# A change to a kernel

A Trainium2 kernel in raw Bass. Each change is traced through the code before it is run; then its result is given, and at the end why.

## The inputs

From the reference program:

~~~python
kernel_name = 'mk_adj_resnorm_d2_adj_r2_9e34f1'
~~~

The reference program's inputs, by name, type and shape:

~~~text
x: float32 [4096, 256]
adj: float32 [4096, 4096]
L0_gnn_Wks: float32 [8, 256, 64]
L0_gnn_Wqs: float32 [8, 256, 64]
L0_gnn_Wvs: float32 [8, 256, 64]
L0_gnn_Wo: float32 [8, 64, 256]
L1_gnn_W_neigh: float32 [256, 256]
L1_gnn_b_neigh: float32 [256]
L1_gnn_W_self: float32 [256, 256]
L1_gnn_b_self: float32 [256]
~~~

## The kernel

This version passes the check below. Parts that the changes do not touch are left out, as marked.

~~~python
from contextlib import ExitStack
import concourse.bass as bass
from concourse import mybir
P = 128
CHUNK = 1024
SUB = 512
LN_EPS = 1e-5
DEG_EPS = 1e-5
MASK_VAL = 1e16
IDENTITY_BIAS = 0.01
LOWEST = -3.0e38
ALU = mybir.AluOpType
# ... lines 13 to 15 left out
F16 = mybir.dt.float16
def gnn_two_layers(nc, x, adj, Wks, Wqs, Wvs, Wo, W_neigh, b_neigh, W_self, b_self, out):
    N, D = x.shape
    H, _, KD = Wks.shape
    T = N // P
    DC = D // P
    NC = N // CHUNK
    NS = N // SUB
# ... lines 24 to 29 stand in the diff
        def sb(name, shape, dt):
            return ctx.enter_context(nc.sbuf_tensor(name, shape, dt))
        def sem(name):
            return ctx.enter_context(nc.semaphore(name))
        kstack = sb("kstack", [P, H, N], F16)
# ... lines 35 to 41 stand in the diff
        wreg = sb("wreg", [P, H, D], F32)
        x_tile = sb("x_tile", [P, D], F32)
        xT_tile = sb("xT_tile", [P, DC, P], F32)
        y_tile = sb("y_tile", [P, D], F32)
        head_parts = sb("head_parts", [P, 2, P], F32)
        head_out = sb("head_out", [P, P], F32)
        diag = sb("diag", [P, P], F32)
# ... lines 49 to 55 stand in the diff
        row_sum = sb("row_sum", [P, 1], F32)
        inv_sum = sb("inv_sum", [P, 1], F32)
        landing, addmask = mask[:, 0, :], mask[:, 1, :]
        x_all = prob[:, :, :].rearrange("p a n -> p (a n)").rearrange("p (t d) -> p t d", d=D)
        xT_all = mask
# ... lines 61 to 65 left out
        h32 = kflat[:, 0:2 * T * D].bitcast(F32).rearrange("p (t d) -> p t d", d=D)
        self_term = kflat[:, 2 * T * D:4 * T * D].bitcast(F32).rearrange("p (t d) -> p t d", d=D)
        hsplit = vflat[:, 0:2 * T * D].rearrange("p (t s d) -> p t s d", t=T, s=2)
# ... lines 69 to 71 left out
        def carve(first, *shape):
            n = 1
            for s in shape:
                n *= s
            v = pflat[:, first:first + n]
            return v if len(shape) == 1 else v.rearrange("p (a b) -> p a b", a=shape[0])
# ... lines 78 to 80 left out
        bias_sum = carve(2560, D)
        hT = carve(2816, DC, P)
        stats = carve(3072, T, 6)
        mean_var = carve(3264, T, 2)
        std_all = carve(3328, T)
        inv_std_all = carve(3360, T)
# ... lines 87 to 90 left out
        o_tile = [carve(5440 + i * D, D) for i in range(2)]
        deg = [carve(5952 + i, 1) for i in range(2)]
        inv_deg = [carve(5956 + i, 1) for i in range(2)]
        stats1 = [carve(5960 + 8 * i, 6) for i in range(2)]
        mean_var1 = [carve(5976 + 2 * i, 2) for i in range(2)]
        std1 = [carve(5980 + i, 1) for i in range(2)]
# ... lines 97 to 107 stand in the diff
        const_ready, const_step = sem("const_ready"), sem("const_step")
        xT_filled, xT_emptied = sem("xT_filled"), sem("xT_emptied")
        kv_filled, kv_hi, kv_lo = sem("kv_filled"), sem("kv_hi"), sem("kv_lo")
        scores_ready, masked_ready, neg_max_ready = (
            sem("scores_ready"), sem("masked_ready"), sem("neg_max_ready"))
        exp_ready, transposed = sem("exp_ready"), sem("transposed")
        hi_ready, lo_ready, av_done = sem("hi_ready"), sem("lo_ready"), sem("av_done")
        parts_ready, head_ready, projected, y_added = (
            sem("parts_ready"), sem("head_ready"), sem("projected"), sem("y_added"))
        sum_ready, inv_ready = sem("sum_ready"), sem("inv_ready")
# ... lines 118 to 129 stand in the diff
            sem("hT_made"), sem("hT_ready"), sem("self_made"), sem("self_ready"))
        adj16_ready, adjT_made, adjT_by_act, adjT_by_dve = (
            sem("adj16_ready"), sem("adjT_made"), sem("adjT_by_act"), sem("adjT_by_dve"))
        agg_done, agg_lo_ready, deg_ready, inv_deg_ready, h_neigh_ready = (
            sem("agg_done"), sem("agg_lo_ready"), sem("deg_ready"), sem("inv_deg_ready"),
            sem("h_neigh_ready"))
        hnT_made, hnT_ready, lin_done, z_step = (
            sem("hnT_made"), sem("hnT_ready"), sem("lin_done"), sem("z_step"))
        std1_ready, out_ready = sem("std1_ready"), sem("out_ready")
        adj_rows = adj.rearrange("(t p) m -> t p m", p=P)
        x_rows = x.rearrange("(t p) d -> t p d", p=P)
        scratch_rows = scratch.rearrange("(t p) d -> t p d", p=P)
        out_rows = out.rearrange("(t p) d -> t p d", p=P)
        block = ctx.enter_context(nc.Block())
        def wait_apart(eng, semaphore, value):
            eng.wait_ge(semaphore, value)
            eng.nop(nofuse=True)
        @block.sync
        def _(sp):
            sp.dma_start(x_all, x.rearrange("(t p) d -> p t d", p=P)).then_inc(x_loaded, 16)
            for c in range(DC):
# ... lines 151 to 154 left out
                sp.dma_start(wq[:, c], Wqs[:, c * P:(c + 1) * P, :].rearrange("h p k -> p h k")
                             ).then_inc(wq_loaded, 16)
            sp.dma_start(x_tile[:, :], x_rows[0]).then_inc(xtile_loaded, 16)
            sp.wait_ge(kv_filled, H * NS + T)
            sp.dma_start(landing, adj_rows[0]).then_inc(adj_loaded, 16)
# ... lines 160 to 185 stand in the diff
                    sp.dma_start(mask[:, i, :], adj_rows[2 * t2 + i + 2]).then_inc(adj1_loaded[i], 16)
                for i in range(2):
                    sp.wait_ge(out_ready, 2 * t2 + i + 1)
                    sp.dma_start(out_rows[2 * t2 + i], o_tile[i]).then_inc(out_stored[i], 16)
            for i in range(2):
                sp.wait_ge(out_ready, T - 2 + i + 1)
                sp.dma_start(out_rows[T - 2 + i], o_tile[i]).then_inc(out_stored[i], 16)
            for i in range(2):
                sp.wait_ge(out_stored[i], 16 * (T // 2))
        @block.gpsimd
        def _(pool):
            pool.memset(ident[:, :], 0.0).then_inc(const_step, 1)
            pool.wait_ge(const_step, 1)
            pool.affine_select(out=ident[:, :], in_=ident[:, :], compare_op=ALU.not_equal, fill=1.0,
                               base=0, pattern=[[-1, P]], channel_multiplier=1).then_inc(const_step, 1)
# ... lines 201 to 257 stand in the diff
                    pe.wait_ge(xT_emptied, n - 7)
                for b in range(BS):
                    blk = n * BS + b
                    mm = pe.transpose(banks[:, n % 8, b * P:(b + 1) * P],
# ... lines 262 to 277 left out
            for t in range(T):
                pe.wait_ge(kv_lo, n - 7)
                for c in range(DC):
                    mm = pe.matmul(banks[:, n % 8, :], xT_all[:, c, t * P:(t + 1) * P],
                                   wv[:, c].rearrange("p h k -> p (h k)"),
                                   start=(c == 0), stop=(c == DC - 1))
                mm.then_inc(kv_filled, 1)
                n += 1
            pe.wait_ge(kv_lo, n)
# ... lines 287 to 303 stand in the diff
            def scores(g, h, c, t):
                if c == 0 and h % HH == 0:
                    pe.wait_ge(q_lo_ready, 2 * t + h // HH + 1)
                if not (isinstance(g, int) and g == 0 and c < 2):
                    pe.wait_ge(masked_ready, g * NC + c - 1)
                for part, q in enumerate((q_hi, q_lo)):
                    for b in range(CHUNK // SUB):
                        mm = pe.matmul(score_ps[c % 2][:, b, :], q[:, h, :],
                                       kstack[:, h, c * CHUNK + b * SUB:c * CHUNK + (b + 1) * SUB],
                                       start=(part == 0), stop=(part == 1), skip_group_check=True)
                mm.then_inc(scores_ready, 1)
# ... lines 315 to 397 stand in the diff
                for c in range(DC):
                    for o in range(2):
                        mm = pe.transpose(banks[:, i, c * D + o * P:c * D + (o + 1) * P],
                                          w_raw[i][:, o, c * P:(c + 1) * P], ident[:, :])
                mm.then_inc(wT_made, 1)
# ... lines 403 to 438 left out
            def turn_neigh(t, i):
                pe.wait_ge(h_neigh_ready, t + 1)
                for c in range(DC):
                    mm = pe.transpose(banks[:, 6, c * P:(c + 1) * P], h_neigh[i][:, c * P:(c + 1) * P],
                                      ident[:, :])
                mm.then_inc(hnT_made, 1)
            def linear(t, i):
                pe.wait_ge(hnT_ready, t + 1)
                for c in range(DC):
                    mm = pe.matmul(banks[:, 7, 0:D], hnT[i][:, c, :], wT[1][:, c, :],
                                   start=(c == 0), stop=(c == DC - 1))
# ... lines 450 to 469 stand in the diff
                act.wait_ge(xT_filled, n + 1)
                blk = n * BS
                act.activation(xT_all[:, blk // T, (blk % T) * P:(blk % T + BS) * P], banks[:, n % 8, :],
                               ACT.Copy).then_inc(xT_emptied, 1)
# ... lines 474 to 480 left out
            for t in range(T):
                act.wait_ge(kv_filled, n + 1)
                act.activation(vstack[:, :, t, 0:KD], banks[:, n % 8, :].rearrange("p (h k) -> p h k", h=H),
                               ACT.Copy).then_inc(kv_hi, 1)
# ... lines 485 to 544 stand in the diff
                               ).then_inc(wT_ready, 1)
            act.wait_ge(eps_ready, 1)
            act.wait_ge(mv_ready, T)
            act.activation(std_all, mean_var[:, :, 1], ACT.Sqrt, bias=eps_col).then_inc(std_ready, 1)
# ... lines 549 to 562 left out
                               ).then_inc(adj16_ready, 1)
            def empty_adj(t, i, k):
                act.wait_ge(adjT_made, 4 * t + k + 1)
                if not (isinstance(t, int) and t < 2):
# ... lines 567 to 599 stand in the diff
            for h in range(H):
                for m in range(NS):
                    dve.wait_ge(kv_hi, n + 1)
                    low = kstack[KD:P, h, m * SUB:(m + 1) * SUB]
                    dve.tensor_tensor(low, banks[KD:P, n % 8, :], low, ALU.subtract).then_inc(kv_lo, 1)
                    n += 1
            for t in range(T):
                dve.wait_ge(kv_hi, n + 1)
                dve.tensor_tensor(vstack[:, :, t, KD:P], banks[:, n % 8, :].rearrange("p (h k) -> p h k", h=H),
                                  vstack[:, :, t, 0:KD], ALU.subtract).then_inc(kv_lo, 1)
                n += 1
# ... lines 611 to 618 stand in the diff
                    wait_apart(dve, mask_ready, t * NC + c + 1)
                wait_apart(dve, scores_ready, g * NC + c + 1)
                cols = slice(c * CHUNK, (c + 1) * CHUNK)
                dve.tensor_tensor_reduce(prob[:, h % 2, cols],
                                         score_ps[c % 2].rearrange("p b n -> p (b n)"), addmask[:, cols],
                                         1.0, LOWEST, ALU.add, ALU.max,
                                         chunk_max[:, h % 2, c:c + 1]).then_inc(masked_ready, 1)
            def max_of_row(g, h):
# ... lines 627 to 650 stand in the diff
            low_q(0, 1)
# ... lines 652 to 712 stand in the diff
                    dve.wait_ge(h_neigh_ready, t - 1)
                dve.tensor_scalar(deg[i], deg_raw[i], DEG_EPS, None, ALU.add).then_inc(inv_deg_ready, 1)
                dve.wait_ge(inv_deg_ready, 2 * t + 1)
                dve.reciprocal(inv_deg[i], deg[i]).then_inc(inv_deg_ready, 1)
            def empty_adj(t, i, k):
                dve.wait_ge(adjT_made, 4 * t + k + 1)
                if not (isinstance(t, int) and t < 2):
# ... lines 720 to 729 stand in the diff
                dve.scalar_tensor_tensor(out=z[i], in0=z[i], scalar=0.0, in1=h32[:, t, :],
                                         op0=ALU.max, op1=ALU.add).then_inc(z_step, 1)
                dve.wait_ge(z_step, 4 * t + 2)
# ... lines 733 to 758 stand in the diff
def kernel(**inputs):
    import numpy as _np
    import concourse.bacc as _bacc
# ... lines 762 to 776 left out
~~~

## The check

Each version is built for the chip and then run in the instruction-level simulator with its race detector on. The run must end, and the outputs must be finite and agree with the reference within bounds. A version can fail by a data race, a semaphore race, a deadlock, NaN or inf, wrong values, a read of memory that it has not written, or a refusal by the build. The simulator fills memory that was never written with NaN and refuses most reads of bytes that still belong to an earlier tile.

## Change 1, to the kernel above

~~~diff
--- before.py
+++ after.py
@@ -24,6 +24,8 @@
     BS = SUB // P
     SCALE = float(KD) ** -0.5
     HH = H // 2
+    NPT = 4
+    Q_HEADS = (3, 4, 7)
     assert 2 * KD == P and D == 2 * P and NC == 4 and NS == 8 and H == 8
     scratch = nc.dram_tensor("x_plus_attention", [N, D], F32, kind="Internal").ap()
     with ExitStack() as ctx:
@@ -35,7 +37,7 @@
         vstack = sb("vstack", [P, H, T, P], F16)
         prob = sb("prob", [P, 2, N], F32)
         mask = sb("mask", [P, 2, N], F32)
-        probT = sb("probT", [P, 2, BS, 2, P], F16)
+        probT = sb("probT", [P, NPT, BS, 2, P], F16)
         q_hi = sb("q_hi", [P, H, P], F16)
         q_lo = sb("q_lo", [P, H, P], F16)
         wq = sb("wq", [P, DC, H, KD], F32)
@@ -49,7 +51,6 @@
         diag_pos = sb("diag_pos", [P, P], F32)
         ident = sb("ident", [P, P], F32)
         not_ident = sb("not_ident", [P, P], F32)
-        ident16 = sb("ident16", [P, P], F16)
         chunk_max = sb("chunk_max", [P, 2, NC], F32)
         neg_max = sb("neg_max", [P, 2], F32)
         chunk_sum = sb("chunk_sum", [P, 2, NC], F32)
@@ -97,11 +98,19 @@
         inv_std1 = [carve(5984 + i, 1) for i in range(2)]
         eps_col = carve(5988, 1)
         deg_raw = [carve(5990 + i, 1) for i in range(2)]
+        ident16 = carve(6016, P // 2).bitcast(F16)
         banks = ctx.enter_context(nc.psum_tensor("banks", [P, 8, 512], F32))
         score_ps = [banks[:, 2 * i:2 * i + 2, :] for i in range(2)]
-        trans_ps = [banks[:, 4 + i, :] for i in range(2)]
-        av_ps = banks[:, 6, 0:2 * P]
-        misc_ps = banks[:, 7, :]
+        turn_ps = [banks[:, 4 + i, :] for i in range(3)]
+        av_ps = banks[:, 7, 0:2 * P]
+        def bank_of(h, use):
+            before = sum(q < h for q in Q_HEADS)
+            late = int(h in Q_HEADS)
+            place = {"project": 4, "queries": 7}.get(use)
+            if place is None:
+                place = use if use < 4 else use + 1 if use < 6 else use + 1 + late
+            return turn_ps[((NS + 1) * h + before + place) % 3]
+        assert (H * (NS + 1) + len(Q_HEADS)) % 3 == 0
         x_loaded, wkv_loaded, wq_loaded, wo_loaded = (
             sem("x_loaded"), sem("wkv_loaded"), sem("wq_loaded"), sem("wo_loaded"))
         xtile_loaded, adj_loaded, y_stored = sem("xtile_loaded"), sem("adj_loaded"), sem("y_stored")
@@ -118,12 +127,12 @@
         xT_made, xT_ready = sem("xT_made"), sem("xT_ready")
         q_made, q_hi_ready, q_lo_ready = sem("q_made"), sem("q_hi_ready"), sem("q_lo_ready")
         pool_step, mask_ready = sem("pool_step"), sem("mask_ready")
-        y_loaded, w1_loaded = sem("y_loaded"), sem("w1_loaded")
+        y_loaded, y_last_loaded, w1_loaded = sem("y_loaded"), sem("y_last_loaded"), sem("w1_loaded")
         adj1_loaded = [sem(f"adj1_loaded_{i}") for i in range(2)]
         out_stored = [sem(f"out_stored_{i}") for i in range(2)]
         stats_ready, mv_ready, std_ready, inv_std_ready, normed = (
             sem("stats_ready"), sem("mv_ready"), sem("std_ready"), sem("inv_std_ready"), sem("normed"))
-        eps_ready, bias_ready = sem("eps_ready"), sem("bias_ready")
+        eps_ready, bias_ready, ident16_ready = sem("eps_ready"), sem("bias_ready"), sem("ident16_ready")
         h_hi_ready, h_lo_ready = sem("h_hi_ready"), sem("h_lo_ready")
         wT_made, wT_ready = sem("wT_made"), sem("wT_ready")
         hT_made, hT_ready, self_made, self_ready = (
@@ -160,26 +169,38 @@
             for half in range(2):
                 sp.dma_start(wreg[half * KD:(half + 1) * KD], Wo.rearrange("h k o -> k h o")
                              ).then_inc(wo_loaded, 16)
-            with sp.Fori(0, T - 1) as t:
+            def next_tile(t):
                 sp.wait_ge(mask_ready, t * NC + NC)
                 sp.dma_start(landing, adj_rows[t + 1]).then_inc(adj_loaded, 16)
+            def store_tile(t):
+                sp.wait_ge(y_added, t * H + H)
+                sp.dma_start(scratch_rows[t], y_tile[:, :]).then_inc(y_stored, 16)
+            def next_x(t):
                 sp.wait_ge(y_added, t * H + 1)
                 sp.dma_start(x_tile[:, :], x_rows[t + 1]).then_inc(xtile_loaded, 16)
-                sp.wait_ge(y_added, t * H + H)
-                sp.dma_start(scratch_rows[t], y_tile[:, :]).then_inc(y_stored, 16)
-            sp.wait_ge(y_added, T * H)
-            sp.dma_start(scratch_rows[T - 1], y_tile[:, :]).then_inc(y_stored, 16)
-            sp.wait_ge(mask_ready, T * NC)
-            sp.wait_ge(masked_ready, T * H * NC)
-            for i in range(2):
-                sp.dma_start(mask[:, i, :], adj_rows[i]).then_inc(adj1_loaded[i], 16)
-            sp.wait_ge(av_done, T * H * NS)
-            sp.wait_ge(y_stored, 16 * T)
-            sp.dma_start(h32, scratch.rearrange("(t p) d -> p t d", p=P)).then_inc(y_loaded, 16)
+            next_tile(0)
+            next_x(0)
+            with sp.Fori(1, T - 1) as t:
+                next_tile(t)
+                store_tile(t - 1)
+                next_x(t)
+            store_tile(T - 2)
+            sp.wait_ge(transposed, (T * H - 1) * NS)
             for i, (w, b) in enumerate(((W_self, b_self), (W_neigh, b_neigh))):
                 sp.dma_start(w_raw[i], w.rearrange("(c p) f -> p c f", p=P)).then_inc(w1_loaded, 16)
                 sp.dma_start(bias_bc[i], b.rearrange("(a f) -> a f", a=1).broadcast_to([P, D])
                              ).then_inc(w1_loaded, 16)
+            sp.wait_ge(scores_ready, T * H * NC)
+            sp.wait_ge(y_stored, 16 * (T - 1))
+            sp.dma_start(h32[:, 0:T - 1, :], scratch[0:(T - 1) * P, :].rearrange("(t p) d -> p t d", p=P)
+                         ).then_inc(y_loaded, 16)
+            sp.wait_ge(mask_ready, T * NC)
+            sp.dma_start(mask[:, 0, :], adj_rows[0]).then_inc(adj1_loaded[0], 16)
+            store_tile(T - 1)
+            sp.wait_ge(y_stored, 16 * T)
+            sp.dma_start(h32[:, T - 1, :], scratch_rows[T - 1]).then_inc(y_last_loaded, 16)
+            sp.wait_ge(masked_ready, T * H * NC)
+            sp.dma_start(mask[:, 1, :], adj_rows[1]).then_inc(adj1_loaded[1], 16)
             with sp.Fori(0, T // 2 - 1) as t2:
                 for i in range(2):
                     sp.wait_ge(adj16_ready, 2 * t2 + i + 1)
@@ -201,57 +222,65 @@
             pool.wait_ge(const_step, 2)
             pool.tensor_scalar(not_ident[:, :], ident[:, :], -1.0, 1.0, ALU.mult, ALU.add
                                ).then_inc(const_ready, 1)
-            pool.tensor_copy(ident16[:, :], ident[:, :]).then_inc(const_ready, 1)
-            pool.wait_ge(const_ready, 2)
-            POOL_STEPS = 6
-            def prepare_mask(t):
-                wait_apart(pool, adj_loaded, 16 * t + 16)
-                base = POOL_STEPS * t
-                pool.tensor_scalar(landing, landing, -1.0, None, ALU.add).then_inc(pool_step, 1)
-                pool.wait_ge(pool_step, base + 1)
+            pool.wait_ge(const_ready, 1)
+            POOL_STEPS = NC + 5
+            def prepare_mask(t, c):
+                cols = slice(c * CHUNK, (c + 1) * CHUNK)
+                if c == 0:
+                    wait_apart(pool, adj_loaded, 16 * t + 16)
+                pool.tensor_scalar(landing[:, cols], landing[:, cols], -1.0, None, ALU.add
+                                   ).then_inc(pool_step, 1)
+            def mask_diagonal(t):
+                base = POOL_STEPS * t + NC
                 here = bass.ds(t * P, P)
+                pool.wait_ge(pool_step, base)
                 pool.tensor_copy(diag[:, :], mask[:, 0, here]).then_inc(pool_step, 1)
-                wait_apart(pool, pool_step, base + 2)
+                wait_apart(pool, pool_step, base + 1)
                 pool.tensor_scalar(diag_pos[:, :], diag[:, :], 0.0, IDENTITY_BIAS / MASK_VAL,
                                    ALU.max, ALU.add).then_inc(pool_step, 1)
-                pool.wait_ge(pool_step, base + 3)
+                pool.wait_ge(pool_step, base + 2)
                 pool.tensor_tensor(diag_pos[:, :], diag_pos[:, :], ident[:, :], ALU.mult
                                    ).then_inc(pool_step, 1)
                 pool.tensor_tensor(diag[:, :], diag[:, :], not_ident[:, :], ALU.mult
                                    ).then_inc(pool_step, 1)
-                wait_apart(pool, pool_step, base + 5)
+                wait_apart(pool, pool_step, base + 4)
                 pool.tensor_tensor(mask[:, 0, here], diag[:, :], diag_pos[:, :], ALU.add
                                    ).then_inc(pool_step, 1)
-                pool.wait_ge(pool_step, base + 6)
-            def write_mask(c):
+            def write_mask(t, c):
+                if c == 0:
+                    wait_apart(pool, pool_step, POOL_STEPS * (t + 1))
                 cols = slice(c * CHUNK, (c + 1) * CHUNK)
                 pool.tensor_scalar(addmask[:, cols], landing[:, cols], MASK_VAL, None, ALU.mult
                                    ).then_inc(mask_ready, 1)
             def sum_parts(g):
                 pool.wait_ge(parts_ready, g + 1)
-                pool.wait_ge(projected, g)
                 pool.tensor_tensor(head_out[:, :], head_parts[:, 0, :], head_parts[:, 1, :], ALU.add
                                    ).then_inc(head_ready, 1)
-            prepare_mask(0)
             for c in range(NC):
-                write_mask(c)
-            def tile(t, last):
+                prepare_mask(0, c)
+            mask_diagonal(0)
+            for c in range(NC):
+                write_mask(0, c)
+            def tile(t, first=False, last=False):
                 for h in range(H):
-                    if h == 2 and not last:
-                        prepare_mask(t + 1)
-                    if h == 7 and not last:
+                    if not (first and h == 0):
+                        sum_parts(t * H + h - 1)
+                    if h in range(1, 1 + NC) and not last:
+                        prepare_mask(t + 1, h - 1)
+                    if h == 5 and not last:
+                        mask_diagonal(t + 1)
+                    if h == 6 and not last:
                         for c in range(NC):
-                            wait_apart(pool, masked_ready, t * H * NC + 7 * NC + c + 1)
-                            write_mask(c)
-                    if h >= 1:
-                        sum_parts(t * H + h - 1)
-                sum_parts(t * H + H - 1)
-            with pool.Fori(0, T - 1) as t:
-                tile(t, False)
-            tile(T - 1, True)
+                            wait_apart(pool, masked_ready, (t * H + H - 1) * NC + c + 1)
+                            write_mask(t + 1, c)
+            tile(0, first=True)
+            with pool.Fori(1, T - 1) as t:
+                tile(t)
+            tile(T - 1, last=True)
+            sum_parts(T * H - 1)
         @block.tensor
         def _(pe):
-            pe.wait_ge(const_ready, 2)
+            pe.wait_ge(const_ready, 1)
             pe.wait_ge(x_loaded, 16)
             for n in range(DC * T // BS):
                 if n >= 8:
@@ -287,17 +316,18 @@
             pe.wait_ge(wq_loaded, 16 * DC)
             pe.wait_ge(wo_loaded, 32)
             def make_xT(t):
+                bank = bank_of(Q_HEADS[0], "queries")
                 pe.wait_ge(xtile_loaded, 16 * t + 16)
                 for c in range(DC):
-                    mm = pe.transpose(misc_ps[:, c * P:(c + 1) * P], x_tile[:, c * P:(c + 1) * P],
-                                      ident[:, :])
+                    mm = pe.transpose(bank[:, c * P:(c + 1) * P], x_tile[:, c * P:(c + 1) * P], ident[:, :])
                 mm.then_inc(xT_made, 1)
             def make_q(t, part):
+                bank = bank_of(Q_HEADS[1 + part], "queries")
                 pe.wait_ge(xT_ready, t + 1)
                 for j in range(HH):
-                    for half in range(2):
-                        for c in range(DC):
-                            mm = pe.matmul(misc_ps[half * KD:(half + 1) * KD, j * P:(j + 1) * P],
+                    for c in range(DC):
+                        for half in range(2):
+                            mm = pe.matmul(bank[half * KD:(half + 1) * KD, j * P:(j + 1) * P],
                                            wq[:, c, part * HH + j, :], xT_tile[:, c, :],
                                            start=(c == 0), stop=(c == DC - 1), skip_group_check=True)
                 mm.then_inc(q_made, 1)
@@ -315,83 +345,93 @@
             def turn(g, h, s):
                 if s % 2 == 0:
                     pe.wait_ge(exp_ready, g * NC + s // 2 + 1)
+                bank = bank_of(h, s)
                 for b in range(BS):
                     m = s * BS + b
-                    mm = pe.transpose(trans_ps[s % 2][:, b * P:(b + 1) * P],
-                                      prob[:, h % 2, m * P:(m + 1) * P], ident[:, :])
+                    mm = pe.transpose(bank[:, b * P:(b + 1) * P], prob[:, h % 2, m * P:(m + 1) * P],
+                                      ident[:, :])
                 mm.then_inc(transposed, 1)
             def values(g, h, s):
                 pe.wait_ge(lo_ready, g * NS + s + 1)
-                if s == 0 and h > 0:
-                    pe.wait_ge(parts_ready, g)
                 for b in range(BS):
                     m = s * BS + b
                     mm = pe.matmul(av_ps, vstack[:, h, m, :],
-                                   probT[:, s % 2, b].rearrange("p s q -> p (s q)"),
+                                   probT[:, s % NPT, b].rearrange("p s q -> p (s q)"),
                                    start=(m == 0), stop=(m == T - 1))
                 mm.then_inc(av_done, 1)
             def project(g, h):
                 pe.wait_ge(head_ready, g + 1)
-                mm = pe.matmul(misc_ps[:, 0:D], head_out[:, :], wreg[:, h, :], start=True, stop=True)
+                mm = pe.matmul(bank_of((h + 1) % H, "project")[:, 0:D], head_out[:, :], wreg[:, h, :],
+                               start=True, stop=True)
                 mm.then_inc(projected, 1)
             make_xT(0)
             make_q(0, 0)
-            pe.wait_ge(q_lo_ready, 1)
             make_q(0, 1)
             for c in range(NC):
                 scores(0, 0, c, 0)
-            def tile(t, last):
+            def tile(t, first=False, last=False):
                 for h in range(H):
                     g = t * H + h
                     ahead = not (last and h == H - 1)
                     nh, nt = (h + 1, t) if h < H - 1 else (0, t + 1)
+                    before = not (first and h == 0)
+                    ph = (h - 1) % H
+                    queries = h in Q_HEADS and not last
                     if ahead:
                         scores(g + 1, nh, 0, nt)
+                    if before and ph in Q_HEADS and not (last and h > 0):
+                        n = Q_HEADS.index(ph)
+                        if n == 0:
+                            pe.wait_ge(xT_ready, t + 2)
+                        else:
+                            pe.wait_ge(q_lo_ready, 2 * t + 2 + n if n == 1 else 2 * t + 2)
                     turn(g, h, 0)
-                    if h > 0:
-                        values(g - 1, h - 1, NS - 1)
+                    if before:
+                        values(g - 1, ph, 6)
+                    turn(g, h, 1)
+                    if before:
+                        values(g - 1, ph, 7)
                     if ahead:
                         scores(g + 1, nh, 1, nt)
-                    turn(g, h, 1)
+                    turn(g, h, 2)
+                    if before:
+                        pe.wait_ge(parts_ready, g)
+                    values(g, h, 0)
+                    turn(g, h, 3)
+                    values(g, h, 1)
                     if ahead:
                         scores(g + 1, nh, 2, nt)
-                    values(g, h, 0)
-                    turn(g, h, 2)
-                    values(g, h, 1)
-                    turn(g, h, 3)
+                    if before:
+                        project(g - 1, ph)
+                    pe.wait_ge(lo_ready, g * NS + 3)
+                    turn(g, h, 4)
+                    values(g, h, 2)
+                    pe.wait_ge(lo_ready, g * NS + 4)
+                    turn(g, h, 5)
+                    values(g, h, 3)
                     if ahead:
                         scores(g + 1, nh, 3, nt)
-                    values(g, h, 2)
-                    turn(g, h, 4)
-                    if h > 0:
-                        project(g - 1, h - 1)
-                    values(g, h, 3)
-                    turn(g, h, 5)
-                    if h == 3 and not last:
+                    if before:
                         pe.wait_ge(y_added, g)
-                        make_xT(t + 1)
-                    if h == 4 and not last:
-                        pe.wait_ge(y_added, g)
-                        make_q(t + 1, 0)
-                    if h == 7 and not last:
-                        pe.wait_ge(y_added, g)
-                        make_q(t + 1, 1)
+                    if queries:
+                        if h == Q_HEADS[0]:
+                            make_xT(t + 1)
+                        else:
+                            make_q(t + 1, Q_HEADS.index(h) - 1)
+                        pe.wait_ge(lo_ready, g * NS + 5)
+                    turn(g, h, 6)
                     values(g, h, 4)
-                    turn(g, h, 6)
+                    if queries:
+                        pe.wait_ge(lo_ready, g * NS + 6)
+                    turn(g, h, 7)
                     values(g, h, 5)
-                    turn(g, h, 7)
-                    values(g, h, 6)
-                    if h == 4 and not last:
-                        pe.wait_ge(q_lo_ready, 2 * t + 3)
-                    if h == 3 and not last:
-                        pe.wait_ge(xT_ready, t + 2)
-                values(t * H + H - 1, H - 1, NS - 1)
-                if not last:
-                    pe.wait_ge(q_lo_ready, 2 * t + 4)
-                project(t * H + H - 1, H - 1)
-            with pe.Fori(0, T - 1) as t:
-                tile(t, False)
-            tile(T - 1, True)
+            tile(0, first=True)
+            with pe.Fori(1, T - 1) as t:
+                tile(t)
+            tile(T - 1, last=True)
+            values(T * H - 1, H - 1, 6)
+            values(T * H - 1, H - 1, 7)
+            project(T * H - 1, H - 1)
             pe.wait_ge(y_added, T * H)
             pe.wait_ge(w1_loaded, 64)
             for i in range(2):
@@ -450,20 +490,30 @@
                 mm.then_inc(lin_done, 1)
             pe.wait_ge(self_ready, T)
             pe.wait_ge(h_lo_ready, T)
+            pe.wait_ge(ident16_ready, 1)
             for k in range(4):
                 turn_adj(0, 0, k)
-            def pair(t2, last):
+            def pair(t2, first=False, last=False):
                 for i in range(2):
                     t = 2 * t2 + i
+                    more = not (last and i == 1)
+                    before = not (first and i == 0)
                     for k in range(4):
-                        if not (last and i == 1):
+                        if more:
                             turn_adj(t + 1, 1 - i, k)
+                        if k == 0 and t2 != 0 if isinstance(t2, int) else k == 0:
+                            pe.wait_ge(h_neigh_ready, t - 1)
                         aggregate(t, i, k)
-                    turn_neigh(t, i)
-                    linear(t, i)
-            with pe.Fori(0, T // 2 - 1) as t2:
-                pair(t2, False)
-            pair(T // 2 - 1, True)
+                        if k == 0 and before:
+                            turn_neigh(t - 1, 1 - i)
+                        if k == 2 and before:
+                            linear(t - 1, 1 - i)
+            pair(0, first=True)
+            with pe.Fori(1, T // 2 - 1) as t2:
+                pair(t2)
+            pair(T // 2 - 1, last=True)
+            turn_neigh(T - 1, 1)
+            linear(T - 1, 1)
         @block.scalar
         def _(act):
             for n in range(DC * T // BS):
@@ -485,60 +535,59 @@
                 n += 1
             def copy_xT(t):
                 act.wait_ge(xT_made, t + 1)
-                act.activation(xT_tile[:, :, :].rearrange("p c q -> p (c q)"), misc_ps[:, 0:D], ACT.Copy
-                               ).then_inc(xT_ready, 1)
+                act.activation(xT_tile[:, :, :].rearrange("p c q -> p (c q)"),
+                               bank_of(Q_HEADS[0], "queries")[:, 0:D], ACT.Copy).then_inc(xT_ready, 1)
             def high_q(t, part):
                 act.wait_ge(q_made, 2 * t + part + 1)
-                act.activation(q_hi[:, part * HH:(part + 1) * HH, :].rearrange("p h q -> p (h q)"), misc_ps,
-                               ACT.Copy, scale=SCALE).then_inc(q_hi_ready, 1)
+                act.activation(q_hi[:, part * HH:(part + 1) * HH, :].rearrange("p h q -> p (h q)"),
+                               bank_of(Q_HEADS[1 + part], "queries"), ACT.Copy, scale=SCALE
+                               ).then_inc(q_hi_ready, 1)
             def exps(g, h, c):
                 if c == 0:
                     act.wait_ge(neg_max_ready, g + 1)
                 cols = prob[:, h % 2, c * CHUNK:(c + 1) * CHUNK]
                 act.activation(cols, cols, ACT.Exp, bias=neg_max[:, h % 2:h % 2 + 1],
                                accum_out=chunk_sum[:, h % 2, c:c + 1]).then_inc(exp_ready, 1)
-            def high(g, s):
+            def high(g, h, s):
                 act.wait_ge(transposed, g * NS + s + 1)
-                act.activation(probT[:, s % 2, :, 0, :], trans_ps[s % 2].rearrange("p (b q) -> p b q", b=BS),
+                act.activation(probT[:, s % NPT, :, 0, :], bank_of(h, s).rearrange("p (b q) -> p b q", b=BS),
                                ACT.Copy).then_inc(hi_ready, 1)
-            def take_parts(g, first):
+            def take_parts(g):
                 act.wait_ge(av_done, g * NS + NS)
-                if not first:
-                    act.wait_ge(head_ready, g)
                 act.activation(head_parts[:, :, :].rearrange("p s q -> p (s q)"), av_ps, ACT.Copy
                                ).then_inc(parts_ready, 1)
             copy_xT(0)
             high_q(0, 0)
             high_q(0, 1)
             exps(0, 0, 0)
-            def tile(t, last):
+            def tile(t, first=False, last=False):
                 for h in range(H):
                     g = t * H + h
                     exps(g, h, 1)
-                    high(g, 0)
-                    if h > 0:
-                        take_parts(g - 1, False)
-                    high(g, 1)
+                    high(g, h, 0)
+                    high(g, h, 1)
+                    if not (first and h == 0):
+                        take_parts(g - 1)
                     exps(g, h, 2)
-                    high(g, 2)
-                    high(g, 3)
+                    high(g, h, 2)
+                    high(g, h, 3)
                     exps(g, h, 3)
-                    high(g, 4)
-                    high(g, 5)
-                    if h == 3 and not last:
-                        copy_xT(t + 1)
-                    if h == 4 and not last:
-                        high_q(t + 1, 0)
-                    if h == 7 and not last:
-                        high_q(t + 1, 1)
+                    high(g, h, 4)
+                    high(g, h, 5)
+                    if h in Q_HEADS and not last:
+                        if h == Q_HEADS[0]:
+                            copy_xT(t + 1)
+                        else:
+                            high_q(t + 1, Q_HEADS.index(h) - 1)
+                    high(g, h, 6)
+                    high(g, h, 7)
                     if not (last and h == H - 1):
                         exps(g + 1, h + 1, 0)
-                    high(g, 6)
-                    high(g, 7)
-                take_parts(t * H + H - 1, False)
-            with act.Fori(0, T - 1) as t:
-                tile(t, False)
-            tile(T - 1, True)
+            tile(0, first=True)
+            with act.Fori(1, T - 1) as t:
+                tile(t)
+            tile(T - 1, last=True)
+            take_parts(T * H - 1)
             for i in range(2):
                 act.wait_ge(wT_made, i + 1)
                 act.activation(wT[i].rearrange("p c o -> p (c o)"), banks[:, i, :], ACT.Copy
@@ -567,33 +616,46 @@
                     act.wait_ge(agg_done, t - 1)
                 act.activation(adjT[i][:, 8 * k * P:8 * (k + 1) * P], banks[:, k, :].bitcast(F16), ACT.Copy
                                ).then_inc(adjT_by_act, 1)
-            def finish(t, i):
+            def scale_low(t, i):
                 act.wait_ge(agg_done, t + 1)
                 act.wait_ge(inv_deg_ready, 2 * t + 2)
                 act.activation(agg_lo[i], banks[:, 4 + i, D:2 * D], ACT.Copy, scale=inv_deg[i]
                                ).then_inc(agg_lo_ready, 1)
+            def copy_neigh(t, i):
                 act.wait_ge(hnT_made, t + 1)
                 act.activation(hnT[i].rearrange("p c q -> p (c q)"), banks[:, 6, 0:D], ACT.Copy
                                ).then_inc(hnT_ready, 1)
+            def deviation(t, i):
                 act.wait_ge(z_step, 4 * t + 4)
                 act.activation(std1[i], mean_var1[i][:, 1:2], ACT.Sqrt, bias=eps_col).then_inc(std1_ready, 1)
-            act.wait_ge(h_lo_ready, T)
             convert(0, 0, 0)
             empty_adj(0, 0, 0)
             empty_adj(0, 0, 2)
             convert(1, 1, 0)
-            def pair(t2, last):
+            def pair(t2, first=False, last=False):
                 for i in range(2):
                     t = 2 * t2 + i
-                    if not (last and i == 1):
+                    more = not (last and i == 1)
+                    before = not (first and i == 0)
+                    if before:
+                        scale_low(t - 1, 1 - i)
+                    if more:
                         empty_adj(t + 1, 1 - i, 0)
+                    if before:
+                        copy_neigh(t - 1, 1 - i)
+                    if more:
                         empty_adj(t + 1, 1 - i, 2)
                     if not last:
                         convert(t + 2, i, t2 + 1)
-                    finish(t, i)
-            with act.Fori(0, T // 2 - 1) as t2:
-                pair(t2, False)
-            pair(T // 2 - 1, True)
+                    if before:
+                        deviation(t - 1, 1 - i)
+            pair(0, first=True)
+            with act.Fori(1, T // 2 - 1) as t2:
+                pair(t2)
+            pair(T // 2 - 1, last=True)
+            scale_low(T - 1, 1)
+            copy_neigh(T - 1, 1)
+            deviation(T - 1, 1)
         @block.vector
         def _(dve):
             n = 0
@@ -611,8 +673,9 @@
             def low_q(t, part):
                 dve.wait_ge(q_hi_ready, 2 * t + part + 1)
                 heads = slice(part * HH, (part + 1) * HH)
-                dve.scalar_tensor_tensor(out=q_lo[:, heads, :].rearrange("p h q -> p (h q)"), in0=misc_ps,
-                                         scalar=SCALE, in1=q_hi[:, heads, :].rearrange("p h q -> p (h q)"),
+                dve.scalar_tensor_tensor(out=q_lo[:, heads, :].rearrange("p h q -> p (h q)"),
+                                         in0=bank_of(Q_HEADS[1 + part], "queries"), scalar=SCALE,
+                                         in1=q_hi[:, heads, :].rearrange("p h q -> p (h q)"),
                                          op0=ALU.mult, op1=ALU.subtract).then_inc(q_lo_ready, 1)
             def add_mask(g, h, c, t):
                 if h == 0:
@@ -627,24 +690,27 @@
                 dve.wait_ge(masked_ready, g * NC + NC)
                 dve.tensor_reduce(neg_max[:, h % 2:h % 2 + 1], chunk_max[:, h % 2, :], AX.X, ALU.max,
                                   negate=True).then_inc(neg_max_ready, 1)
-            def low(g, s):
+            def low(g, h, s):
                 dve.wait_ge(hi_ready, g * NS + s + 1)
-                dve.tensor_tensor(probT[:, s % 2, :, 1, :], trans_ps[s % 2].rearrange("p (b q) -> p b q", b=BS),
-                                  probT[:, s % 2, :, 0, :], ALU.subtract).then_inc(lo_ready, 1)
-            def invert_sum(g, h):
+                dve.tensor_tensor(probT[:, s % NPT, :, 1, :], bank_of(h, s).rearrange("p (b q) -> p b q", b=BS),
+                                  probT[:, s % NPT, :, 0, :], ALU.subtract).then_inc(lo_ready, 1)
+            def sum_row(g, h):
                 dve.wait_ge(exp_ready, g * NC + NC)
                 dve.tensor_reduce(row_sum[:, :], chunk_sum[:, h % 2, :], AX.X, ALU.add).then_inc(sum_ready, 1)
+            def invert_sum(g):
                 dve.wait_ge(sum_ready, g + 1)
                 dve.reciprocal(inv_sum[:, :], row_sum[:, :]).then_inc(inv_ready, 1)
             def add_head(g, h, t):
                 dve.wait_ge(projected, g + 1)
                 dve.wait_ge(inv_ready, g + 1)
-                if h == 0:
-                    dve.wait_ge(y_stored, 16 * t)
+                if h > 0:
+                    dve.wait_ge(y_added, g)
+                else:
                     dve.wait_ge(xtile_loaded, 16 * t + 16)
-                else:
-                    dve.wait_ge(y_added, g)
-                dve.scalar_tensor_tensor(out=y_tile[:, :], in0=misc_ps[:, 0:D], scalar=inv_sum[:, 0:1],
+                    if not (isinstance(t, int) and t == 0):
+                        dve.wait_ge(y_stored, 16 * t)
+                dve.scalar_tensor_tensor(out=y_tile[:, :], in0=bank_of((h + 1) % H, "project")[:, 0:D],
+                                         scalar=inv_sum[:, 0:1],
                                          in1=x_tile[:, :] if h == 0 else y_tile[:, :],
                                          op0=ALU.mult, op1=ALU.add).then_inc(y_added, 1)
             low_q(0, 0)
@@ -652,61 +718,70 @@
             for c in range(NC):
                 add_mask(0, 0, c, 0)
             max_of_row(0, 0)
-            def tile(t, last):
+            def tile(t, first=False, last=False):
                 for h in range(H):
                     g = t * H + h
                     ahead = not (last and h == H - 1)
                     nh, nt = (h + 1, t) if h < H - 1 else (0, t + 1)
                     if ahead:
                         add_mask(g + 1, nh, 0, nt)
+                    low(g, h, 0)
+                    low(g, h, 1)
+                    if ahead:
                         add_mask(g + 1, nh, 1, nt)
-                    low(g, 0)
-                    low(g, 1)
-                    low(g, 2)
+                    low(g, h, 2)
+                    low(g, h, 3)
                     if ahead:
                         add_mask(g + 1, nh, 2, nt)
-                    low(g, 3)
-                    if h > 0:
-                        add_head(g - 1, h - 1, t)
-                    low(g, 4)
+                    if not (first and h == 0):
+                        add_head(g - 1, (h - 1) % H, t)
+                    sum_row(g, h)
+                    low(g, h, 4)
+                    invert_sum(g)
+                    low(g, h, 5)
                     if ahead:
                         add_mask(g + 1, nh, 3, nt)
                         max_of_row(g + 1, nh)
-                    low(g, 5)
-                    if h == 4 and not last:
-                        low_q(t + 1, 0)
-                    if h == 7 and not last:
-                        low_q(t + 1, 1)
-                    low(g, 6)
-                    low(g, 7)
-                    invert_sum(g, h)
-                add_head(t * H + H - 1, H - 1, t)
-            with dve.Fori(0, T - 1) as t:
-                tile(t, False)
-            tile(T - 1, True)
+                    if h in Q_HEADS[1:] and not last:
+                        low_q(t + 1, Q_HEADS.index(h) - 1)
+                    low(g, h, 6)
+                    low(g, h, 7)
+            tile(0, first=True)
+            with dve.Fori(1, T - 1) as t:
+                tile(t)
+            tile(T - 1, last=True)
+            add_head(T * H - 1, H - 1, T - 1)
             dve.memset(eps_col, LN_EPS).then_inc(eps_ready, 1)
+            dve.tensor_copy(ident16, ident[:, :]).then_inc(ident16_ready, 1)
+            dve.wait_ge(y_loaded, 16)
+            for t in range(T + 1):
+                if t < T:
+                    if t == T - 1:
+                        dve.wait_ge(y_last_loaded, 16)
+                    dve.bn_stats(stats[:, t, :], h32[:, t, :]).then_inc(stats_ready, 1)
+                if t > 0:
+                    dve.wait_ge(stats_ready, t)
+                    dve.bn_aggr(mean_var[:, t - 1, :], stats[:, t - 1, :]).then_inc(mv_ready, 1)
             dve.wait_ge(w1_loaded, 64)
             dve.tensor_tensor(bias_sum, bias_bc[0], bias_bc[1], ALU.add).then_inc(bias_ready, 1)
-            dve.wait_ge(y_loaded, 16)
-            for t in range(T):
-                dve.bn_stats(stats[:, t, :], h32[:, t, :]).then_inc(stats_ready, 1)
-                dve.wait_ge(stats_ready, t + 1)
-                dve.bn_aggr(mean_var[:, t, :], stats[:, t, :]).then_inc(mv_ready, 1)
             dve.wait_ge(std_ready, 1)
             dve.reciprocal(inv_std_all, std_all).then_inc(inv_std_ready, 1)
             dve.wait_ge(inv_std_ready, 1)
             dve.wait_ge(mv_ready, T)
-            for t in range(T):
-                dve.tensor_scalar(h32[:, t, :], h32[:, t, :], mean_var[:, t, 0:1], inv_std_all[:, t:t + 1],
-                                  ALU.subtract, ALU.mult).then_inc(normed, 1)
             dve.wait_ge(bias_ready, 1)
-            for t in range(T):
-                dve.wait_ge(h_hi_ready, t + 1)
-                dve.tensor_tensor(hsplit[:, t, 1, :], h32[:, t, :], hsplit[:, t, 0, :], ALU.subtract
-                                  ).then_inc(h_lo_ready, 1)
-                dve.wait_ge(self_made, t + 1)
-                dve.tensor_tensor(self_term[:, t, :], banks[:, 3, 0:D], bias_sum, ALU.add
-                                  ).then_inc(self_ready, 1)
+            AHEAD = 2
+            for t in range(T + AHEAD):
+                if t < T:
+                    dve.tensor_scalar(h32[:, t, :], h32[:, t, :], mean_var[:, t, 0:1],
+                                      inv_std_all[:, t:t + 1], ALU.subtract, ALU.mult).then_inc(normed, 1)
+                if t >= AHEAD:
+                    u = t - AHEAD
+                    dve.wait_ge(h_hi_ready, u + 1)
+                    dve.tensor_tensor(hsplit[:, u, 1, :], h32[:, u, :], hsplit[:, u, 0, :], ALU.subtract
+                                      ).then_inc(h_lo_ready, 1)
+                    dve.wait_ge(self_made, u + 1)
+                    dve.tensor_tensor(self_term[:, u, :], banks[:, 3, 0:D], bias_sum, ALU.add
+                                      ).then_inc(self_ready, 1)
             def degree(t, i):
                 dve.wait_ge(adj16_ready, t + 1)
                 if not (isinstance(t, int) and t < 2):
@@ -720,10 +795,11 @@
                     dve.wait_ge(agg_done, t - 1)
                 dve.tensor_copy(adjT[i][:, 8 * k * P:8 * (k + 1) * P], banks[:, k, :].bitcast(F16)
                                 ).then_inc(adjT_by_dve, 1)
-            def finish(t, i, t2):
+            def neighbours(t, i):
                 dve.wait_ge(agg_lo_ready, t + 1)
                 dve.scalar_tensor_tensor(out=h_neigh[i], in0=banks[:, 4 + i, 0:D], scalar=inv_deg[i],
                                          in1=agg_lo[i], op0=ALU.mult, op1=ALU.add).then_inc(h_neigh_ready, 1)
+            def add_and_relu(t, i):
                 dve.wait_ge(lin_done, t + 1)
                 dve.tensor_tensor(z[i], banks[:, 7, 0:D], self_term[:, t, :], ALU.add).then_inc(z_step, 1)
                 dve.wait_ge(z_step, 4 * t + 1)
@@ -733,26 +809,37 @@
                 dve.bn_stats(stats1[i], z[i]).then_inc(z_step, 1)
                 wait_apart(dve, z_step, 4 * t + 3)
                 dve.bn_aggr(mean_var1[i], stats1[i]).then_inc(z_step, 1)
+            def normalise(t, i, stored):
                 dve.wait_ge(std1_ready, t + 1)
                 dve.reciprocal(inv_std1[i], std1[i]).then_inc(inv_std_ready, 1)
                 dve.wait_ge(inv_std_ready, t + 2)
-                dve.wait_ge(out_stored[i], 16 * t2)
+                if not (isinstance(stored, int) and stored <= 0):
+                    dve.wait_ge(out_stored[i], 16 * stored)
                 dve.tensor_scalar(o_tile[i], z[i], mean_var1[i][:, 0:1], inv_std1[i],
                                   ALU.subtract, ALU.mult).then_inc(out_ready, 1)
             degree(0, 0)
             empty_adj(0, 0, 1)
             empty_adj(0, 0, 3)
-            def pair(t2, last):
+            def pair(t2, first=False, last=False):
                 for i in range(2):
                     t = 2 * t2 + i
-                    if not (last and i == 1):
+                    more = not (last and i == 1)
+                    if not (first and i == 0):
+                        neighbours(t - 1, 1 - i)
+                    if more:
                         degree(t + 1, 1 - i)
                         empty_adj(t + 1, 1 - i, 1)
                         empty_adj(t + 1, 1 - i, 3)
-                    finish(t, i, t2)
-            with dve.Fori(0, T // 2 - 1) as t2:
-                pair(t2, False)
-            pair(T // 2 - 1, True)
+                    if not (first and i == 0):
+                        add_and_relu(t - 1, 1 - i)
+                        normalise(t - 1, 1 - i, t2 - 1 + i)
+            pair(0, first=True)
+            with dve.Fori(1, T // 2 - 1) as t2:
+                pair(t2)
+            pair(T // 2 - 1, last=True)
+            neighbours(T - 1, 1)
+            add_and_relu(T - 1, 1)
+            normalise(T - 1, 1, T // 2 - 1)
 _INS = ['x', 'adj', 'L0_gnn_Wks', 'L0_gnn_Wqs', 'L0_gnn_Wvs', 'L0_gnn_Wo',
         'L1_gnn_W_neigh', 'L1_gnn_b_neigh', 'L1_gnn_W_self', 'L1_gnn_b_self']
 _OUTS = [((4096, 256), 'float32')]
~~~

### Trace

1. Diff in order.
- Constants NPT=4, Q_HEADS=(3,4,7).
- `probT` doubles to 8192 B; `ident16` moves into `carve(6016, 64)`.
- PSUM: rotating `turn_ps` on banks 4, 5, 6; `av_ps` moves to bank 7; `bank_of` picks the rotating bank.
- New semaphores `y_last_loaded`, `ident16_ready`.
- SP: tile 0 peeled, stage 2 loads split and moved earlier.
- Pool: mask work cut into chunks, `projected` wait removed.
- PE: new order and waits, project one head late, `make_q` loops swapped; stage 2 pipelined.
- ACT: `probT[s % NPT]`, `head_ready` and `h_lo_ready` waits removed.
- DVE: new order, `sum_row`/`invert_sum` split, statistics and stage 2 pipelined.

2. SBUF. 65536·2 (kstack, vstack) + 32768·2 (prob, mask) = 196608; +8192 probT = 204800; +4096 q_hi/q_lo = 208896; +4096 wq = 212992; +8192 wreg = 221184; +4096 (x_tile, xT_tile, y_tile, head_parts) = 225280; +512 head_out = 225792; +2048 (diag, diag_pos, ident, not_ident) = 227840; +80 small = 227920 B. The active size is 229376 B, so it fits in that. The passing version, at 224080 B, already exceeded 208 KiB, so the 16 KiB scratch was not charged to it. Some risk remains.

3. `ident16` and early stage 2 loads. Which bytes of `prob` are they? `pflat` is defined in left-out lines; if it is flat `prob`, float 6016 is slot 1. The DVE copy follows `add_head(T*H-1)`, whose `projected` wait comes after every transpose, and PE waits `ident16_ready`. `w_raw` is loaded after `transposed >= 2040`, i.e. through g=254, the last user of slot 0; its offset is left out, but it comes before 2560. `h32` overwrites kstack only after `scores_ready >= T*H*NC`. `landing` is reloaded after `mask_ready >= T*NC`, `addmask` after the last `masked_ready`. All are covered on the printed lines.

4. Is the SP order able to deadlock? Trip t=1: `next_tile(1)` waits mask_ready 8, met by Pool in tile 0 h=6; `store_tile(0)` waits y_added 8, made in DVE head g=8; `next_x(1)` waits 9, and `add_head(8,0,1)` needs y_stored 16, already issued. It proceeds. The last trip is t=30, loading row tile 31; then `store_tile(30)` and later 31. Pool's h=6 wait for masked_ready of g=7 needs `add_head(5)`, whose `sum_parts(5)` Pool has already done. No cycle.

5. Pool counts. POOL_STEPS=9: four chunks plus copy, max/add, two mults, final add. Base is 9t+4; the waits base, +1, +2, +4 and 9(t+1) match.

6. Removed waits on `head_out` and `head_parts`. Could `sum_parts(g)` overwrite `head_out` before `project(g-1)` reads it? It waits `parts_ready g+1`, from `take_parts(g)`, from `av_done` of values(g,7), which PE issues after `project(g-1)`. The Trainium skill's TensorE page says matmuls complete in program order. The same chain includes PE's `head_ready` wait, covering `head_parts`. `av_ps` is guarded by `pe.wait_ge(parts_ready, g)` before values(g,h,0).

7. `probT` with four slots. high(s) overwrites what values(s-4) read; turn(4) follows values(0), turn(5) values(1), turn(6) values(2), turn(7) values(3), next turn(0) values(4), turn(1) values(5), turn(2) values(6), turn(3) values(7). Every overwrite is ordered through `transposed`.

8. `make_q` with c outside half: the halves write partitions 0-63 and 64-127, different quadrants. The second start therefore leaves the first half's written bits alone, and each j finishes before the next.

9. Initial queries: banks are (27+7)%3=1 → 5, (36+1+7)%3=2 → 6, (63+2+7)%3=0 → 4. turn(0,0,0) uses bank 4 and waits exp_ready 1; ACT issues exps after high_q(0,1), and exps needs neg_max_ready, which DVE issues after low_q(0,1). In-order engines carry that.

10. Rotation, non-query head: places s0..s3 = 0..3, project 4, s4 5, s5 6, s6 7, s7 8. Each use must wait for the readers three places back.
- s3 after values(0), covering s0.
- Project after values(1), covering s1.
- s4 after `lo_ready g*NS+3`; s5 after +4.
- s6 after `y_added g`, covering project.
- s7 after values(4), whose wait is +5.
- Next s0 after values(5); s1 and s2 after values(6) and (7).

All hold.

11. Query head in tiles 0..30: query place 7, s6 place 8, s7 place 9. The query bank last held project, covered by `y_added g`. s6 follows s4, covered by `pe.wait_ge(lo_ready, g * NS + 5)` under `if queries:`. s7 follows s5, covered by the +6 wait. The next s0 reuses the query bank: xT_ready t+2, q_lo_ready 2t+3, and 2t+2 for new t match the producers' counts.

12. Now the last tile, t=31. `queries = h in Q_HEADS and not last` is False at h=3, so both extra waits vanish. Does `bank_of` also drop the place? It does not: `late = int(h in Q_HEADS)` ignores `last`. For h=3, g=251: s4 is (27+0+5)%3=2, bank 6; s6 is (27+0+8)%3=2, bank 6. s5 is 33%3=0, bank 4; s7 is 36%3=0, bank 4.

13. What else might order turn(251,3,6) behind low(251,3,4)? PE's preceding waits:
- values(251,3,3): lo_ready g*NS+4, only s3.
- scores(252,4,3,31): masked_ready 252·4+2, i.e. add_mask c=1, which DVE issues before low 2.
- y_added 251: add_head(250), before sum_row and low 4 on DVE.
- turn's own exp_ready 251·4+4: exps(g,3), which ACT issues before high(g,4).

None depends on high(4) or low(4). values(g,h,4), which waits +5, is issued after turn 6. So PE's transpose into bank 6 is unordered with ACT's and DVE's reads of `bank_of(3,4)`. The Trainium skill's PSUM page calls simultaneous accesses of two engines to one bank and quadrant a collision, and here the bytes are the same too.

14. The same head's turn 7 writes bank 4 after only lo +5, while low(5) needs +6: a second unordered pair. h=4 (36+1+5=42, +8=45, both 0) and h=7 (63+2+5=70, +8=73, both 1) repeat it. The next s0 in this tile is safe, since y_added covers project.

15. Stage 2. `aggregate(t)` waits h_neigh_ready t-1 for bank 4+i. linear(t-1) writes bank 7 after hnT_ready t, which follows DVE's neighbours(t-1), issued after add_and_relu(t-2). `normalise` counts: i=0 uses slot 1 with t2-1, i=1 slot 0 with t2; both match. The removed `h_lo_ready` wait on ACT matters only for where `adj16` lies, in left-out lines; PE still waits h_lo_ready before transposing.

16. Weighing: no cycle, count error or illegal operand was found. The missing lo_ready waits in the last tile's heads 3, 4 and 7 leave PE writes unordered with ACT and DVE reads of the same PSUM bytes. Wrong values would be a later consequence. The forecast is a data race, first at g=251 between turn 6 and the readers of s4.

Verdict before the run: it fails with a data race (chance of passing: 6 in 100).

### Result

The version failed with a data race.

~~~text
PsumBankConflict: PSUM bank conflict (core 0): PE WRITE(banks) and the earlier Activation READ(banks) both use PSUM bank 6, partitions 0-31, and nothing orders them: the earlier instruction is Activation instruction #3480 and engine PE is only synchronized with Activation instructions through #3479.
Prior Instruction I-5394 : ACT Activation wait:S[transposed]>=2013 out=[dt.float16@probT_set:[[4096, 128], [256, 4], [1, 128]]] in=[dt.float32@banks_set+3072:[[4096, 128], [1, 512]], 0, 1, 0] func=ActivationFunctionType.Copy  update:S[hi_ready]++1
Current Instruction I-3317 :  PE Matmult wait:S[exp_ready]>=1008 out=[dt.float32@banks_set+3072:[[4096, 128], [1, 128]]] in=[dt.float32@ident_set:[[128, 128], [1, 128]], dt.float32@prob_set+7168:[[8192, 128], [1, 128]]] start_tensor_calc=True stop_tensor_calc=True is_transpose=True tile_size=(128, 128) tile_position=(0, 0) 
~~~

## Trying a fix

Step 12 found it: `transposed` >= 2013 is 251*8+5, Activation reading s4; PE's `exp_ready` >= 1008 is turn 6, also bank 6. Both `lo_ready` waits must follow `h in Q_HEADS`. Separately, ACT's `convert(t + 2)` precedes `deviation(t - 1)`, whose output SP awaits before loading `convert`'s row: a hidden deadlock.

~~~diff
--- before.py
+++ after.py
@@ -419,8 +419,9 @@
                         else:
                             make_q(t + 1, Q_HEADS.index(h) - 1)
+                    if h in Q_HEADS:
                         pe.wait_ge(lo_ready, g * NS + 5)
                     turn(g, h, 6)
                     values(g, h, 4)
-                    if queries:
+                    if h in Q_HEADS:
                         pe.wait_ge(lo_ready, g * NS + 6)
                     turn(g, h, 7)
@@ -646,8 +647,8 @@
                     if more:
                         empty_adj(t + 1, 1 - i, 2)
+                    if before:
+                        deviation(t - 1, 1 - i)
                     if not last:
                         convert(t + 2, i, t2 + 1)
-                    if before:
-                        deviation(t - 1, 1 - i)
             pair(0, first=True)
             with act.Fori(1, T // 2 - 1) as t2:
~~~

Turns 6 and 7 of heads 3, 4 and 7 now wait for low 4 and low 5 in every tile, and no later producer is needed for those counts. With `deviation(1)` before `convert(4)`, SP can store row tile 1 and load row tile 4. The moved wait needs only `linear(t - 1)`, already fed by `copy_neigh`. The main risk is stage 2, which this failed run did not reach and whose `convert` and `turn_adj` bodies are left out. Chance of passing: 80 in 100.

The patched version passed the check.

The pass bears out both `lo_ready` waits for step 12's race; it was not run on a chip. They cure it without extra order. The swap was not tested alone, and "a hidden deadlock" guesses at `convert`'s left-out wait: likely, not shown. The swap adds order: `convert(t + 2)` now follows `deviation(t - 1)`'s `z_step` wait. The try's "needs only `linear(t - 1)`" is too narrow: that count comes from `add_and_relu(t - 1)`, which DVE issues after `degree(t + 1)` and two `empty_adj` calls for tile t + 1, so it also needs `turn_adj(t + 1, 1 - i, 3)`, whose body is left out. SP's loads could instead run ahead of its stores.

## Why change 1 failed

Wherever the index brings a PSUM bank back, the new write must be ordered after the bank's last readers, by a wait of its own or by an earlier one. `bank_of` skips a place by `h in Q_HEADS` alone, so `not last` may guard the query matmuls but not the two waits. Since `lo_ready` follows `hi_ready`, the waits order both readers. Before the change, s4 and s6 shared `trans_ps[0]`, and `values(g, h, 4)`, with its `lo_ready` wait, stood before `turn(g, h, 6)` in every tile.

The rule comes from the message and the PSUM page: two engines on one bank and quadrant must be ordered. On a chip an overlap raises `PSUM_COLLISION` with corrupt reads, and an early transpose could overwrite what `low(4)` still needs.

The second fault, likely a deadlock, has its own rule: a load must not queue behind a store whose data needs work that an engine issues after waiting for that load. SP's trip 0 waits `out_ready` 2 before trip 1 loads row 4. Before the change `finish(1, 1)` came ahead of `convert(4, 0, 2)`.

The trace in hindsight. Steps 12 and 13 decided it: one bank for s4 and s6, and no PE wait reaching `high(4)`. Step 14's further pairs recount correctly, and the patched version orders them too.

Step 16's "No cycle, count error or illegal operand was found" missed a likely cycle. Step 4's "No cycle" looked only at SP's stage 1 loop, and step 15 skipped SP, where trip 0 needs `out_ready` 2 before row 4 is loaded. `convert(4, 0, 2)`, ahead of `deviation(1, 1)`, likely waits for that row; its wait is in left-out lines. The patched version lacks this cycle, but no run showed the deadlock.

The build accepted the allocation, which settles step 2's doubt for this check. Step 3 rested on left-out `pflat` and `w_raw` offsets, step 15 on the unseen place of `adj16`.

To carry over. When a rotating PSUM bank index counts a place that a peeled last tile leaves unused, check there that the waits for the readers of the other places follow the index's condition and not that of the dropped work. When compute stages are pipelined one step later, recheck the DMA queue's order of loads and stores for a cycle.
